# A change to a kernel

A Trainium2 kernel in raw Bass. Each change is traced through the code before it is run; then its result is given, and at the end why.

## The inputs

From the reference program:

~~~python
kernel_name = 'mk_gnn_preln_d2_gnn_r32_9a7814'
~~~

The reference program's inputs, by name, type and shape:

~~~text
x: float32 [50000, 128]
src: int32 [25000]
dst: int32 [25000]
edge_attr_128: float32 [25000, 128]
L0_gnn_W: float32 [128, 128]
L0_gnn_b: float32 [128]
L0_gnn_eps: float32 [1]
L1_gnn_u: float32 [16, 128]
L1_gnn_W1: float32 [128, 512]
L1_gnn_b1: float32 [128]
L1_gnn_W2: float32 [128, 384]
L1_gnn_b2: float32 [128]
~~~

## The kernel

This version passes the check below. Parts that the changes do not touch are left out, as marked.

~~~python
from contextlib import ExitStack
import concourse.bass as bass
from concourse import mybir
ALU = mybir.AluOpType
ACT = mybir.ActivationFunctionType
AX = mybir.AxisListType
F32 = mybir.dt.float32
I32 = mybir.dt.int32
P = 128
ROWS = 4
BATCH = P * ROWS
PAIR = 2 * P
UNROLL = 4
BAND_BELOW = 2
BAND_ABOVE = 2
LN_EPS = 1e-5
class Plan:
    def __init__(self, count, dense0=None, edge0=None):
        self.count, self.dense0, self.edge0 = count, dense0, edge0
        ends = [b + count for b in (dense0, edge0) if b is not None]
        self.steps = max(ends)
    def has_dense(self, s):
        return self.dense0 is not None and self.dense0 <= s < self.dense0 + self.count
    def has_edge(self, s):
        return self.edge0 is not None and self.edge0 <= s < self.edge0 + self.count
    def pattern(self, tick, reach):
        near = []
        for s in range(tick - reach, tick + reach + 1):
            near.append((self.has_dense(s), self.has_edge(s),
                         self.dense0 is not None and s == self.dense0 + self.count - 1,
                         self.edge0 is not None and s == self.edge0 + self.count - 1))
        return near
class Step:
    def __init__(self, plan, turn, slot, known):
        self.plan, self.turn, self.slot, self.known = plan, turn, slot, known
    def at(self, offset):
        s = self.slot + offset
        return Step(self.plan, self.turn + s // UNROLL, s % UNROLL, self.known + offset)
    @property
    def number(self):
        return self.turn * UNROLL + self.slot
    @property
    def dense(self):
        return self.plan.has_dense(self.known)
    @property
    def edge(self):
        return self.plan.has_edge(self.known)
    @property
    def batch(self):
        return self.number - self.plan.dense0
    @property
    def pair(self):
        return self.number - self.plan.edge0
    @property
    def last_batch(self):
        return self.known == self.plan.dense0 + self.plan.count - 1
    @property
    def last_pair(self):
        return self.known == self.plan.edge0 + self.plan.count - 1
def count_before(step, start, per=1):
    return (step.number - start) * per
def uses_of_slot(step, start):
    first = start + (step.known - start) % UNROLL
    return (step.number - first) // UNROLL + 1 if isinstance(step.turn, int) else \
        step.turn + (step.slot - first) // UNROLL + 1
def run_steps(eng, plan, body, reach=5):
    tick, end = -reach, plan.steps + reach
    while tick < end:
        run = tick
        while run < end and plan.pattern(run, reach) == plan.pattern(tick, reach):
            run += 1
        start = tick + (-tick) % UNROLL
        turns = max(0, (run - start) // UNROLL)
        if turns >= 2 and tick >= 0:
            for s in range(tick, start):
                body(Step(plan, s // UNROLL, s % UNROLL, s))
            with eng.Fori(start // UNROLL, start // UNROLL + turns) as turn:
                for slot in range(UNROLL):
                    body(Step(plan, turn, slot, start + slot))
            tick = start + UNROLL * turns
        else:
            body(Step(plan, tick // UNROLL, tick % UNROLL, tick))
            tick += 1
def gnn_kernel(nc, x, src, dst, edge_attr, W0, b0, eps, u, W1, b1, W2, b2, out):
    N, D = x.shape
    E = src.shape[0]
    assert D == P
    n_batch = -(-N // BATCH)
    n_pair = -(-E // PAIR)
# ... lines 90 to 94 left out
    tail_edges = E - (n_pair - 1) * PAIR
    assert P < tail_edges < PAIR
    pad_edges = n_pair * PAIR - E
    x1_dram = nc.dram_tensor("x1_scratch", (N + 2 * P, D), F32, kind="Internal").ap()
    agg_dram = nc.dram_tensor("agg_scratch", (N + 2 * P, D), F32, kind="Internal").ap()
    dst_dram = nc.dram_tensor("dst_padded", (n_pair * PAIR,), I32, kind="Internal").ap()
    src_dram = nc.dram_tensor("src_padded", (n_pair * PAIR,), I32, kind="Internal").ap()
    with ExitStack() as ctx:
        def sb(name, shape, dt=F32):
            return ctx.enter_context(nc.sbuf_tensor(name, shape, dt))
        def sem(name):
            return ctx.enter_context(nc.semaphore(name))
        ident = sb("ident", [P, P])
# ... lines 108 to 116 left out
        dst_f = sb("dst_f", [P, n_pair, 2])
        to_dump = sb("to_dump", [P, n_pair, 2])
        index = sb("index", [P, n_pair, 6], I32)
        same = sb("same", [P, n_pair, 3 * P])
        fast = sb("fast", [1, 1], I32)
        X = sb("X", [P, UNROLL, 8, P])
        H = sb("H", [P, 2, 8, P])
        stats = sb("stats", [P, 2, 8, 6])
        total = sb("total", [P, 2, 8])
# ... lines 126 to 145 left out
        bank = [ctx.enter_context(nc.psum_tensor(f"bank{i}", [P, 4, P], F32)) for i in range(8)]
# ... lines 147 to 153 left out
        brow = H[0:1, 1, 0:2, :]
        pad_dst = sb("pad_dst", [1, pad_edges], I32)
        pad_src = sb("pad_src", [1, pad_edges], I32)
        dump_i = sb("dump_i", [P, 2], I32)
        dump_f = sb("dump_f", [P, 2])
        base_i = sb("base_i", [P, 1], I32)
        base_f = sb("base_f", [P, 1])
        bound = sb("bound", [P, 4])
        ok = sb("ok", [P, 1])
        ones_col = sb("ones_col", [P, 1])
        zero_row = H[:, 0, 1, :]
        with ExitStack() as setup:
            def ssem(name):
                return ctx.enter_context(nc.semaphore(name))
# ... lines 168 to 172 left out
            dump_zeroed = ssem("dump_zeroed")
            consts = ssem("consts")
            dve_consts = ssem("dve_consts")
            pairs_f = ssem("pairs_f")
            turned = ssem("turned")
            w_ready = ssem("w_ready")
            biased = ssem("biased")
            chain = ssem("chain")
            counted = ssem("counted")
            block = setup.enter_context(nc.Block())
            @block.sync
            def _(sp):
                sp.dma_start(w1_in[:, :, :], W1.rearrange("o (c k) -> o c k", c=4)).then_inc(weights_in, 16)
                sp.dma_start(w2_in[:, 0:3, :], W2.rearrange("o (c k) -> o c k", c=3)).then_inc(weights_in, 16)
                sp.dma_start(w0_edge[:, :], W0).then_inc(weights_in, 16)
                with nc.allow_non_contiguous_dma(reason="one vector, a number to a partition"):
                    sp.dma_start(u_col[:, :], u[0:1, :].rearrange("a d -> d a")).then_inc(weights_in, 16)
                sp.dma_start(eps_col[:, :], eps.rearrange("(a d) -> a d", a=1).partition_broadcast(P)).then_inc(weights_in, 16)
                for r in range(ROWS):
                    sp.dma_start(b0_row[:, r, :], b0.rearrange("(a d) -> a d", a=1)).then_inc(rows_in, 16)
                sp.dma_start(brow[:, 0, :], b1.rearrange("(a d) -> a d", a=1)).then_inc(rows_in, 16)
                sp.dma_start(brow[:, 1, :], b2.rearrange("(a d) -> a d", a=1)).then_inc(rows_in, 16)
                sp.dma_start(dst_dram[0:E], dst).then_inc(padded, 16)
                sp.dma_start(src_dram[0:E], src).then_inc(padded, 16)
                sp.wait_ge(pads_ready, 2)
                sp.dma_start(dst_dram[E:n_pair * PAIR], pad_dst[0:1, :]).then_inc(padded, 16)
                sp.dma_start(src_dram[E:n_pair * PAIR], pad_src[0:1, :]).then_inc(padded, 16)
                sp.wait_ge(padded, 64)
                for t, of in enumerate((src_dram, dst_dram)):
                    sp.dma_start(pair_i[t], of.rearrange("(q h e) -> q h e", h=2, e=P)).then_inc(pairs_in, 16)
                sp.wait_ge(dve_consts, 4)
                for h in range(2):
                    sp.dma_start(x1_dram[N + h * P:N + (h + 1) * P, :], zero_row).then_inc(dump_zeroed, 16)
                for h in range(2):
                    sp.dma_start(agg_dram[N + h * P:N + (h + 1) * P, :], zero_row).then_inc(dump_zeroed, 16)
                sp.wait_ge(dump_zeroed, 64)
            @block.gpsimd
            def _(pool):
                nc.gpsimd.iota(pad_dst[:, :], pattern=[[1, pad_edges]], base=N + 2 * P - pad_edges,
                               channel_multiplier=0).then_inc(pads_ready, 1)
                nc.gpsimd.memset(pad_src[:, :], 0).then_inc(pads_ready, 1)
                nc.gpsimd.iota(dump_i[:, :], pattern=[[P, 2]], base=N, channel_multiplier=1).then_inc(consts, 1)
                nc.gpsimd.iota(base_i[:, :], pattern=[[0, 1]], base=0, channel_multiplier=BATCH).then_inc(consts, 1)
                pool.wait_ge(dve_consts, 2)
                nc.gpsimd.affine_select(out=ident[:, :], in_=ident[:, :], compare_op=ALU.not_equal, fill=1.0,
                                        base=0, pattern=[[-1, P]], channel_multiplier=1).then_inc(consts, 1)
                nc.gpsimd.affine_select(out=later[:, :], in_=later[:, :], compare_op=ALU.is_gt, fill=0.0,
                                        base=0, pattern=[[1, PAIR]], channel_multiplier=-1).then_inc(consts, 1)
            @block.tensor
            def _(pe):
                pe.wait_ge(consts, 4)
                pe.wait_ge(weights_in, 80)
                for c in range(4):
                    nc.tensor.transpose(bank[0][:, c, :], w1_in[:, c, :], ident[:, :])
                for c in range(3):
                    last = nc.tensor.transpose(bank[1][:, c, :], w2_in[:, c, :], ident[:, :])
                last.then_inc(turned, 1)
                pe.wait_ge(pairs_f, 2)
                for t in range(2):
                    for h in range(2):
                        last = nc.tensor.transpose(bank[2][:, 2 * t + h, 0:n_pair], pair_f[t][:, h, :],
                                                   ident[0:n_pair, 0:n_pair])
                last.then_inc(turned, 1)
                pe.wait_ge(w_ready, 3)
                pe.wait_ge(rows_in, 16 * (ROWS + 2))
                pe.wait_ge(dve_consts, 5)
                for c, wu in enumerate((w1T[:, 3, :], w2T[:, 2, :])):
                    nc.tensor.matmul(bank[3][:, c, :], u_wide, wu, start=True, stop=False)
                    last = nc.tensor.matmul(bank[3][:, c, :], ones_row[:, :], brow[:, c, :], start=False, stop=True)
                last.then_inc(biased, 1)
                pe.wait_ge(chain, 6)
                nc.tensor.matmul(bank[4][0:1, 0, 0:1], ok[0:n_pair, :], ones_col[0:n_pair, :],
                                 start=True, stop=True).then_inc(counted, 1)
            @block.vector
            def _(dve):
                nc.vector.memset(ident[:, :], 0.0).then_inc(dve_consts, 1)
                nc.vector.memset(later[:, :], 1.0).then_inc(dve_consts, 1)
                nc.vector.memset(ones_col[:, :], 1.0).then_inc(dve_consts, 1)
                nc.vector.memset(zero_row, 0.0).then_inc(dve_consts, 1)
                nc.vector.memset(ones_row[:, :], 1.0).then_inc(dve_consts, 1)
                nc.vector.memset(eps_ln[:, :], LN_EPS).then_inc(dve_consts, 1)
                dve.wait_ge(pairs_in, 32)
                for t in range(2):
                    nc.vector.tensor_copy(pair_f[t], pair_i[t]).then_inc(pairs_f, 1)
                dve.wait_ge(consts, 4)
                nc.vector.tensor_copy(dump_f[:, :], dump_i[:, :]).then_inc(chain, 1)
                nc.vector.tensor_copy(base_f[:, :], base_i[:, :]).then_inc(chain, 1)
                dve.wait_ge(pairs_f, 2)
                nc.vector.tensor_reduce(bound[0:n_pair, 0:1], pair_f[1], AX.XY, ALU.max).then_inc(chain, 1)
                nc.vector.tensor_reduce(bound[0:n_pair, 1:2], pair_f[1], AX.XY, ALU.min).then_inc(chain, 1)
                dve.wait_ge(chain, 4)
                nc.vector.tensor_scalar(bound[0:n_pair, 2:3], bound[0:n_pair, 0:1], base_f[0:n_pair, :],
                                        float((BAND_ABOVE + 1) * BATCH), ALU.subtract, ALU.is_lt).then_inc(chain, 1)
                dve.wait_ge(chain, 5)
                nc.vector.tensor_scalar(bound[0:n_pair, 3:4], bound[0:n_pair, 1:2], base_f[0:n_pair, :],
                                        float(-BAND_BELOW * BATCH), ALU.subtract, ALU.is_ge).then_inc(w_ready, 1)
                dve.wait_ge(w_ready, 1)
                nc.vector.tensor_tensor(ok[0:n_pair, :], bound[0:n_pair, 2:3], bound[0:n_pair, 3:4],
                                        ALU.mult).then_inc(chain, 1)
                dve.wait_ge(weights_in, 80)
                nc.vector.tensor_scalar(u_wide, zero_row, u_col[:, :], None, ALU.add).then_inc(w_ready, 1)
                nc.vector.tensor_scalar(eps_col[:, :], eps_col[:, :], 1.0, None, ALU.add).then_inc(chain, 1)
                dve.wait_ge(turned, 1)
                nc.vector.tensor_copy(w1T[:, :, :], bank[0][:, :, :])
                nc.vector.tensor_copy(w2T[:, :, :], bank[1][:, 0:3, :]).then_inc(w_ready, 1)
                dve.wait_ge(chain, 7)
                nc.vector.tensor_scalar(w0_node[:, :], w0_edge[:, :], eps_col[:, :], None, ALU.mult)
                dve.wait_ge(turned, 2)
                for t in range(2):
                    for h in range(2):
                        nc.vector.tensor_copy(index[:, :, 2 * t + h], bank[2][:, 2 * t + h, 0:n_pair])
                for h in range(2):
                    last = nc.vector.tensor_copy(dst_f[:, :, h], bank[2][:, 2 + h, 0:n_pair])
                last.then_inc(chain, 1)
                dve.wait_ge(chain, 8)
                for h in range(2):
                    nc.vector.tensor_scalar(to_dump[:, :, h], dst_f[:, :, h], -1.0, dump_f[:, h:h + 1],
                                            ALU.mult, ALU.add)
                dve.wait_ge(biased, 1)
                for r in range(2):
                    nc.vector.tensor_copy(c1_row[:, r, :], bank[3][0:1, 0, :])
                for r in range(ROWS):
                    nc.vector.tensor_copy(c2_fill[:, r, :], bank[3][:, 1, :])
                dve.wait_ge(counted, 1)
                nc.vector.tensor_scalar(fast[:, :], bank[4][0:1, 0, 0:1], float(n_pair) - 0.5, None,
                                        ALU.is_ge).then_inc(chain, 1)
                dve.wait_ge(chain, 9)
        def node_rows(table, step):
            if step.last_batch:
                rows = table[N - tail_nodes:N, :].rearrange("(p r) d -> p r d", r=tail_rows)
                return rows, tail_parts, tail_rows
            rows = table[bass.ds(step.batch * BATCH, BATCH), :].rearrange("(p r) d -> p r d", r=ROWS)
            return rows, P, ROWS
        def normalised(step, second):
            lo = 0 if step.dense else 4
            hi = (8 if second else 6) if step.edge else 4
            return lo, hi
        semaphores = {}
        def layer_phase(name, second, fast_plan, slow_plan, fill=False):
            with ExitStack() as scope:
                def psem(what, of=None):
                    key = f"{of or layer}_{what}"
                    if key not in semaphores:
                        semaphores[key] = ctx.enter_context(nc.semaphore(key))
                    return semaphores[key]
# ... lines 318 to 321 left out
                agg_loaded = [psem(f"agg_loaded{i}") for i in range(2)]
                stored = [psem(f"stored{i}") for i in range(2)]
                filled = psem("filled")
                scattered = psem("scattered")
                staged = psem("staged")
                placed = psem("placed")
                same_ready = psem("same_ready")
# ... lines 329 to 350 left out
                n_src = 4 if second else 2
                gather_from = x1_dram if second else x
                scatter_to = agg_dram if second else x1_dram
                def both_plans(eng, program):
                    flag = eng.value_load(fast[0:1, 0:1])
                    if slow_plan is None or fast_plan is None:
                        with eng.If(flag != 0 if slow_plan is None else flag == 0):
                            program(slow_plan or fast_plan)
                    else:
                        with eng.If(flag != 0):
                            program(fast_plan)
                        with eng.Else():
                            program(slow_plan)
                block = scope.enter_context(nc.Block())
                @block.sync
                def _(sp):
                    def program(plan):
                        d0, e0 = plan.dense0, plan.edge0
                        def tick(now):
                            ahead = now.at(3)
                            if ahead.dense:
                                if now.at(-1).dense:
                                    sp.wait_ge(node_out_ready, count_before(now, d0))
                                rows, parts, r = node_rows(x1_dram if second else x, ahead)
                                sp.dma_start(X[0:parts, ahead.slot, 0:r, :], rows).then_inc(x_in[ahead.slot], 16)
                            ahead = now.at(2)
                            if ahead.edge and second:
                                if now.at(-2).edge:
                                    sp.wait_ge(edge_flipped, count_before(now.at(-1), e0))
                                if ahead.last_pair:
                                    first = (n_pair - 1) * PAIR
                                    sp.dma_start(attr[:, ahead.slot, 0, :], edge_attr[first:first + P, :])\
                                      .then_inc(side_in[ahead.slot], 16)
                                    sp.dma_start(attr[0:tail_edges - P, ahead.slot, 1, :],
                                                 edge_attr[first + P:E, :]).then_inc(side_in[ahead.slot], 16)
                                else:
                                    rows = edge_attr[bass.ds(ahead.pair * PAIR, PAIR), :]
                                    sp.dma_start(attr[:, ahead.slot, :, :], rows.rearrange("(h e) d -> e h d", h=2))\
                                      .then_inc(side_in[ahead.slot], 16)
                            if ahead.edge and not second:
                                if now.at(-2).edge:
                                    sp.wait_ge(same_ready, count_before(now.at(-1), e0))
                                row = dst_dram[bass.ds(ahead.pair * PAIR, PAIR)].rearrange("(a e) -> a e", a=1)
                                sp.dma_start(dst_row[:, ahead.slot, :], row.partition_broadcast(P))\
                                  .then_inc(side_in[ahead.slot], 16)
                            if now.dense and not second:
                                rows, parts, r = node_rows(agg_dram, now)
                                sp.dma_start(rows, c2_fill[0:parts, 0:r, :]).then_inc(filled, 16)
                            done = now.at(-1)
                            if done.dense:
                                sp.wait_ge(node_out_ready, count_before(now, d0))
                                rows, parts, r = node_rows(out if second else x1_dram, done)
                                sp.dma_start(rows, node_out[0:parts, done.slot % 2, 0:r, :])\
                                  .then_inc(stored[done.slot % 2], 16)
                            if now.dense and second:
                                if e0 is not None:
                                    last_pair = now.at(BAND_ABOVE - d0 + e0)
                                    sp.wait_ge(scattered, count_before(last_pair.at(1), e0, 32) if last_pair.edge
                                               else 32 * n_pair)
                                if now.at(-2).dense:
                                    sp.wait_ge(z_link, count_before(now.at(-1), d0))
                                rows, parts, r = node_rows(agg_dram, now)
                                sp.dma_start(agg_in[0:parts, now.slot % 2, 0:r, :], rows)\
                                  .then_inc(agg_loaded[now.slot % 2], 16)
                        run_steps(sp, plan, tick)
                        if d0 is not None:
                            for s in range(2):
                                sp.wait_ge(stored[s], 16 * len(range(s, n_batch, 2)))
                            if not second:
                                sp.wait_ge(filled, 16 * n_batch)
                    both_plans(sp, program)
                @block.gpsimd
                def _(pool):
                    def program(plan):
                        d0, e0 = plan.dense0, plan.edge0
                        if e0 is None:
                            return
                        def tick(now):
                            done = now.at(-3 if second else -2)
                            if done.edge:
                                pool.wait_ge(edge_out_ready, count_before(done.at(1), e0))
                                pool.wait_ge(placed, count_before(done.at(1), e0))
                                if done.at(-1).edge:
                                    pool.wait_ge(scattered, count_before(done, e0, 32))
                                if d0 is not None and not second:
                                    reach = e0 - BAND_ABOVE
                                    whole = done.at(-reach)
                                    if whole.dense:
                                        pool.wait_ge(stored[whole.slot % 2], slot2_uses(whole, d0) * 16)
                                        pool.wait_ge(stored[1 - whole.slot % 2], slot2_uses(whole.at(-1), d0) * 16)
                                    else:
                                        for s in range(2):
                                            pool.wait_ge(stored[s], 16 * len(range(s, n_batch, 2)))
                                pool.sem_inc(pool_passed, 1)
                                for h in range(2):
                                    nc.gpsimd.indirect_dma_start(
                                        out=scatter_to[:, :],
                                        out_offset=bass.IndirectOffsetOnAxis(
                                            ap=scatter_at[:, done.slot, h:h + 1], axis=0),
                                        in_=edge_out[:, done.slot % 2, h, :], in_offset=None,
                                        compute_op=ALU.add).then_inc(scattered, 16)
                            ahead = now.at(3)
                            if ahead.edge:
                                pool.wait_ge(staged, count_before(ahead.at(1), e0))
                                if now.at(-1).edge:
                                    pool.wait_ge(h_ready, count_before(now, 0))
                                pool.sem_inc(pool_passed, 1)
                                for c in range(n_src):
                                    nc.gpsimd.indirect_dma_start(
                                        out=X[:, ahead.slot, 4 + c, :], out_offset=None,
                                        in_=gather_from[:, :],
                                        in_offset=bass.IndirectOffsetOnAxis(
                                            ap=gather_at[:, ahead.slot, c:c + 1], axis=0))\
                                        .then_inc(edge_in[ahead.slot], 16)
                        run_steps(pool, plan, tick)
                        pool.wait_ge(scattered, 32 * n_pair)
                    both_plans(pool, program)
                @block.vector
                def _(dve):
                    def program(plan):
                        d0, e0 = plan.dense0, plan.edge0
                        def tick(now):
# ... lines 473 to 482 left out
                            if done.dense and second:
                                dve.wait_ge(agg_loaded[w], slot2_uses(done, d0) * 16)
                                nc.vector.tensor_tensor(node_out[:, w, :, :], bank[6][:, :, :], agg_in[:, w, :, :],
                                                        ALU.add).then_inc(z_link, 1)
                                dve.wait_ge(z_link, count_before(now, d0))
                                nc.vector.scalar_tensor_tensor(out=node_out[:, w, :, :], in0=node_out[:, w, :, :],
# ... lines 489 to 492 left out
                            if older.edge and second:
                                dve.wait_ge(projected, count_before(now.at(-1), e0))
                                if now.at(-4).edge:
                                    dve.wait_ge(scattered, count_before(now.at(-3), e0, 32))
                                nc.vector.tensor_copy(edge_out[:, older.slot % 2, :, :], bank[4][:, 0:2, :])\
                                    .then_inc(edge_out_ready, 1)
                            if done.edge and second:
                                if now.at(-5).edge:
                                    dve.wait_ge(scattered, count_before(now.at(-4), e0, 32))
                                nc.vector.tensor_copy(scatter_at[:, done.slot, :],
                                                      index[:, bass.ds(done.pair, 1), 4:6]
                                                      .rearrange("p a c -> p (a c)")).then_inc(placed, 1)
# ... lines 505 to 548 left out
                            if has_far:
                                dve.wait_ge(stat_link, count_before(far, 0, 3) + 2)
                                nc.vector.scalar_tensor_tensor(out=gap[:, q, lo:hi], in0=gap[:, q, lo:hi],
                                                               scalar=P / 4.0, in1=gap[:, q, lo:hi],
                                                               op0=ALU.mult, op1=ALU.mult).then_inc(stat_link, 1)
                            if compare:
                                nc.vector.tensor_tensor_reduce(masked[:, PAIR:PAIR + P], eq[:, PAIR:], later[:, 0:P],
                                                               1.0, 0.0, ALU.mult, ALU.add, n_later[:, v, 1:2])\
                                    .then_inc(idx_link, 1)
                            if has_far:
                                dve.wait_ge(stat_link, count_before(far.at(1), 0, 3))
                                nc.vector.tensor_tensor(spread[:, q, lo:hi], spread[:, q, lo:hi],
                                                        gap[:, q, lo:hi], ALU.add).then_inc(mv_ready, 1)
                            if compare:
                                dve.wait_ge(idx_link, count_before(near, e0, 3) + 1)
# ... lines 564 to 568 left out
                                nc.vector.reciprocal(rstd[:, q, lo:hi], sd[:, q, lo:hi]).then_inc(rstd_link, 1)
                            if compare:
                                if now.at(-3).edge:
                                    dve.wait_ge(scattered, count_before(now.at(-2), e0, 32))
                                dve.wait_ge(idx_link, count_before(near, e0, 3) + 2)
                                nc.vector.tensor_tensor(scatter_at[:, near.slot, :], moved[:, :], mine, ALU.add)\
                                    .then_inc(placed, 1)
                                nc.vector.tensor_tensor(row, moved[:, :], mine, ALU.add).then_inc(idx_link, 1)
                            if has_far:
                                dve.wait_ge(rstd_link, count_before(far.at(1), 0))
                                nc.vector.scalar_tensor_tensor(out=nmr[:, q, lo:hi], in0=total[:, q, lo:hi],
                                                               scalar=-0.5, in1=rstd[:, q, lo:hi],
                                                               op0=ALU.mult, op1=ALU.mult).then_inc(coef_ready, 1)
                        run_steps(dve, plan, tick)
                    both_plans(dve, program)
                @block.scalar
                def _(act):
                    def program(plan):
                        d0, e0 = plan.dense0, plan.edge0
                        def tick(now):
                            nxt, later_step = now.at(1), now.at(2)
                            w = now.slot % 2
                            def deviation():
                                lo, hi = normalised(later_step, second)
                                r = later_step.slot % 2
                                act.wait_ge(mv_ready, count_before(now.at(3), 0))
                                nc.scalar.activation(sd[:, r, lo:hi], spread[:, r, lo:hi], ACT.Sqrt,
                                                     bias=eps_ln[:, :], scale=1.0 / P).then_inc(sd_ready, 1)
# ... lines 597 to 612 left out
                            def copy_hT():
                                act.wait_ge(flipped, count_before(now.at(1), d0))
                                if now.at(-1).dense:
                                    act.wait_ge(node_made, count_before(now, d0))
                                nc.scalar.copy(hT[:, :, :], bank[w if not second else 5][:, :, :])\
                                    .then_inc(hT_ready, 1)
                            def copy_sumT(of):
                                act.wait_ge(summed, count_before(of.at(1), e0))
                                if of.at(-1).edge:
                                    act.wait_ge(projected, count_before(of, e0))
                                nc.scalar.copy(sumT[:, :, :], bank[3 if second else 2][:, 0:2, :])\
                                    .then_inc(sumT_ready, 1)
                            done = now.at(-1)
                            if not second:
# ... lines 627 to 634 left out
                                if done.edge:
                                    act.wait_ge(projected, count_before(now, e0))
                                    if now.at(-3).edge:
                                        act.wait_ge(scattered, count_before(now.at(-2), e0, 32))
                                    nc.scalar.copy(edge_out[:, done.slot % 2, :, :], bank[3][:, 0:2, :])\
                                        .then_inc(edge_out_ready, 1)
                                if now.edge:
                                    act.wait_ge(same_ready, count_before(now.at(1), e0))
                                    nc.scalar.copy(same[:, bass.ds(now.pair, 1), :].rearrange("p a c -> p (a c)"),
                                                   equal[:, w, :]).then_inc(same_kept, 1)
                                return
                            normalise(0, 3)
                            if now.edge:
                                act.wait_ge(edge_flipped, count_before(now.at(1), e0))
                                if now.at(-1).edge:
                                    act.wait_ge(msg_made, count_before(now, e0))
                                nc.scalar.copy(eT[:, 0:4, :], bank[0][:, :, :])
                                nc.scalar.copy(eT[:, 4:6, :], bank[1][:, 0:2, :]).then_inc(eT_ready, 1)
# ... lines 653 to 674 left out
                            def flip_dense():
                                if now.at(-1).dense:
                                    pe.wait_ge(hT_ready, count_before(now, d0))
                                for r in range(ROWS):
                                    last = nc.tensor.transpose(bank[5 if second else w][:, r, :],
                                                               H[:, w, r, :], ident[:, :])
                                last.then_inc(flipped, 1)
                            def sums(of, lhs, to):
                                if of.at(-1).edge:
                                    pe.wait_ge(sumT_ready, count_before(of, e0))
                                eq = (same[:, bass.ds(of.pair, 1), :].rearrange("p a c -> p (a c)") if second
                                      else equal[:, w, :])
                                nc.tensor.matmul(to[:, 0:2, :].rearrange("p a c -> p (a c)"), lhs[0],
                                                 eq[:, 0:PAIR], start=True, stop=False)
                                nc.tensor.matmul(to[:, 1, :], lhs[1], eq[:, PAIR:], start=False, stop=True)\
                                    .then_inc(summed, 1)
                            def project(of, weight, to):
                                pe.wait_ge(sumT_ready, count_before(of.at(1), e0))
                                if of.at(-1).edge:
                                    pe.wait_ge(edge_out_ready, count_before(of, e0))
                                for h in range(2):
                                    last = nc.tensor.matmul(to[:, h, :], sumT[:, h, :], weight, start=True, stop=True)
                                last.then_inc(projected, 1)
# ... lines 698 to 761 left out
        def slot2_uses(step, start):
            return uses_in_two(step, start)
# ... lines 764 to 768 left out
def uses_in_two(step, start):
    per_turn = UNROLL // 2
    first = start + (step.known - start) % 2
    if isinstance(step.turn, int):
        return (step.number - first) // 2 + 1
    return step.turn * per_turn + (step.slot - first) // 2 + 1
_INS = ['x', 'src', 'dst', 'edge_attr_128', 'L0_gnn_W', 'L0_gnn_b', 'L0_gnn_eps', 'L1_gnn_u',
        'L1_gnn_W1', 'L1_gnn_b1', 'L1_gnn_W2', 'L1_gnn_b2']
def kernel(**inputs):
# ... lines 778 to 783 left out
    for name in _INS:
        a = _np.ascontiguousarray(inputs[name])
        arrays[f"in_{name}_dram"] = a
        args.append(nc.dram_tensor(f"in_{name}_dram", a.shape, _mybir.dt.from_np(a.dtype), kind="ExternalInput").ap())
    x = inputs['x']
    out = nc.dram_tensor("out_0_dram", x.shape, _mybir.dt.from_np(_np.dtype('float32')), kind="ExternalOutput").ap()
# ... lines 790 to 793 left out
~~~

## The check

Each version is built for the chip and then run in the instruction-level simulator with its race detector on. The run must end, and the outputs must be finite and agree with the reference within bounds. A version can fail by a data race, a semaphore race, a deadlock, NaN or inf, wrong values, a read of memory that it has not written, or a refusal by the build. The simulator fills memory that was never written with NaN and refuses most reads of bytes that still belong to an earlier tile.

## Change 1, to the kernel above

~~~diff
--- before.py
+++ after.py
@@ -63,7 +63,7 @@
     first = start + (step.known - start) % UNROLL
     return (step.number - first) // UNROLL + 1 if isinstance(step.turn, int) else \
         step.turn + (step.slot - first) // UNROLL + 1
-def run_steps(eng, plan, body, reach=5):
+def run_steps(eng, plan, body, reach=7):
     tick, end = -reach, plan.steps + reach
     while tick < end:
         run = tick
@@ -95,8 +95,10 @@
     tail_edges = E - (n_pair - 1) * PAIR
     assert P < tail_edges < PAIR
     pad_edges = n_pair * PAIR - E
-    x1_dram = nc.dram_tensor("x1_scratch", (N + 2 * P, D), F32, kind="Internal").ap()
-    agg_dram = nc.dram_tensor("agg_scratch", (N + 2 * P, D), F32, kind="Internal").ap()
+    DUMPS = 4
+    assert n_pair % 2 == 0
+    x1_dram = nc.dram_tensor("x1_scratch", (N + DUMPS * P, D), F32, kind="Internal").ap()
+    agg_dram = nc.dram_tensor("agg_scratch", (N + DUMPS * P, D), F32, kind="Internal").ap()
     dst_dram = nc.dram_tensor("dst_padded", (n_pair * PAIR,), I32, kind="Internal").ap()
     src_dram = nc.dram_tensor("src_padded", (n_pair * PAIR,), I32, kind="Internal").ap()
     with ExitStack() as ctx:
@@ -119,6 +121,7 @@
         index = sb("index", [P, n_pair, 6], I32)
         same = sb("same", [P, n_pair, 3 * P])
         fast = sb("fast", [1, 1], I32)
+        landed = sb("landed", [1, n_pair], I32)
         X = sb("X", [P, UNROLL, 8, P])
         H = sb("H", [P, 2, 8, P])
         stats = sb("stats", [P, 2, 8, 6])
@@ -154,10 +157,14 @@
         brow = H[0:1, 1, 0:2, :]
         pad_dst = sb("pad_dst", [1, pad_edges], I32)
         pad_src = sb("pad_src", [1, pad_edges], I32)
-        dump_i = sb("dump_i", [P, 2], I32)
-        dump_f = sb("dump_f", [P, 2])
+        dump_i = sb("dump_i", [P, DUMPS], I32)
+        dump_f = sb("dump_f", [P, DUMPS])
         base_i = sb("base_i", [P, 1], I32)
         base_f = sb("base_f", [P, 1])
+        least_f = H[0:1, 1, 2, 0:n_pair]
+        overlap = H[0:1, 1, 3, 0:n_pair]
+        extreme = H[0:1, 1, 4:6, 0:n_pair]
+        least_i = H[0:1, 1, 6, 0:n_pair].bitcast(I32)
         bound = sb("bound", [P, 4])
         ok = sb("ok", [P, 1])
         ones_col = sb("ones_col", [P, 1])
@@ -179,6 +186,7 @@
             biased = ssem("biased")
             chain = ssem("chain")
             counted = ssem("counted")
+            table_link = ssem("table_link")
             block = setup.enter_context(nc.Block())
             @block.sync
             def _(sp):
@@ -201,18 +209,21 @@
                 for t, of in enumerate((src_dram, dst_dram)):
                     sp.dma_start(pair_i[t], of.rearrange("(q h e) -> q h e", h=2, e=P)).then_inc(pairs_in, 16)
                 sp.wait_ge(dve_consts, 4)
-                for h in range(2):
+                for h in range(DUMPS):
                     sp.dma_start(x1_dram[N + h * P:N + (h + 1) * P, :], zero_row).then_inc(dump_zeroed, 16)
-                for h in range(2):
+                for h in range(DUMPS):
                     sp.dma_start(agg_dram[N + h * P:N + (h + 1) * P, :], zero_row).then_inc(dump_zeroed, 16)
-                sp.wait_ge(dump_zeroed, 64)
+                sp.wait_ge(dump_zeroed, 2 * DUMPS * 16)
             @block.gpsimd
             def _(pool):
-                nc.gpsimd.iota(pad_dst[:, :], pattern=[[1, pad_edges]], base=N + 2 * P - pad_edges,
+                nc.gpsimd.iota(pad_dst[:, :], pattern=[[1, pad_edges]], base=N + DUMPS * P - pad_edges,
                                channel_multiplier=0).then_inc(pads_ready, 1)
                 nc.gpsimd.memset(pad_src[:, :], 0).then_inc(pads_ready, 1)
-                nc.gpsimd.iota(dump_i[:, :], pattern=[[P, 2]], base=N, channel_multiplier=1).then_inc(consts, 1)
+                nc.gpsimd.iota(dump_i[:, :], pattern=[[P, DUMPS]], base=N, channel_multiplier=1).then_inc(consts, 1)
                 nc.gpsimd.iota(base_i[:, :], pattern=[[0, 1]], base=0, channel_multiplier=BATCH).then_inc(consts, 1)
+                nc.gpsimd.iota(least_i[:, 0::2], pattern=[[32, n_pair // 2]], base=-32, channel_multiplier=0)
+                nc.gpsimd.iota(least_i[:, 1::2], pattern=[[32, n_pair // 2]], base=0,
+                               channel_multiplier=0).then_inc(consts, 1)
                 pool.wait_ge(dve_consts, 2)
                 nc.gpsimd.affine_select(out=ident[:, :], in_=ident[:, :], compare_op=ALU.not_equal, fill=1.0,
                                         base=0, pattern=[[-1, P]], channel_multiplier=1).then_inc(consts, 1)
@@ -220,7 +231,7 @@
                                         base=0, pattern=[[1, PAIR]], channel_multiplier=-1).then_inc(consts, 1)
             @block.tensor
             def _(pe):
-                pe.wait_ge(consts, 4)
+                pe.wait_ge(consts, 5)
                 pe.wait_ge(weights_in, 80)
                 for c in range(4):
                     nc.tensor.transpose(bank[0][:, c, :], w1_in[:, c, :], ident[:, :])
@@ -232,6 +243,11 @@
                     for h in range(2):
                         last = nc.tensor.transpose(bank[2][:, 2 * t + h, 0:n_pair], pair_f[t][:, h, :],
                                                    ident[0:n_pair, 0:n_pair])
+                last.then_inc(turned, 1)
+                pe.wait_ge(chain, 4)
+                for m in range(2):
+                    last = nc.tensor.transpose(bank[4][0:1, 1 + m, 0:n_pair], bound[0:n_pair, m:m + 1],
+                                               ident[0:n_pair, 0:n_pair])
                 last.then_inc(turned, 1)
                 pe.wait_ge(w_ready, 3)
                 pe.wait_ge(rows_in, 16 * (ROWS + 2))
@@ -254,7 +270,7 @@
                 dve.wait_ge(pairs_in, 32)
                 for t in range(2):
                     nc.vector.tensor_copy(pair_f[t], pair_i[t]).then_inc(pairs_f, 1)
-                dve.wait_ge(consts, 4)
+                dve.wait_ge(consts, 5)
                 nc.vector.tensor_copy(dump_f[:, :], dump_i[:, :]).then_inc(chain, 1)
                 nc.vector.tensor_copy(base_f[:, :], base_i[:, :]).then_inc(chain, 1)
                 dve.wait_ge(pairs_f, 2)
@@ -285,9 +301,18 @@
                     last = nc.vector.tensor_copy(dst_f[:, :, h], bank[2][:, 2 + h, 0:n_pair])
                 last.then_inc(chain, 1)
                 dve.wait_ge(chain, 8)
-                for h in range(2):
-                    nc.vector.tensor_scalar(to_dump[:, :, h], dst_f[:, :, h], -1.0, dump_f[:, h:h + 1],
-                                            ALU.mult, ALU.add)
+                for d in range(DUMPS):
+                    of = (slice(None), slice(d // 2, None, 2), d % 2)
+                    nc.vector.tensor_scalar(to_dump[of], dst_f[of], -1.0, dump_f[:, d:d + 1], ALU.mult, ALU.add)
+                dve.wait_ge(turned, 3)
+                nc.vector.tensor_copy(extreme, bank[4][0:1, 1:3, 0:n_pair]).then_inc(table_link, 1)
+                nc.vector.tensor_copy(least_f, least_i).then_inc(table_link, 1)
+                dve.wait_ge(table_link, 2)
+                nc.vector.tensor_tensor(overlap[:, 1:], extreme[:, 1, 1:], extreme[:, 0, 0:n_pair - 1],
+                                        ALU.is_le).then_inc(table_link, 1)
+                dve.wait_ge(table_link, 3)
+                nc.vector.scalar_tensor_tensor(out=landed[:, 1:], in0=overlap[:, 1:], scalar=32.0, in1=least_f[:, 1:],
+                                               op0=ALU.mult, op1=ALU.add)
                 dve.wait_ge(biased, 1)
                 for r in range(2):
                     nc.vector.tensor_copy(c1_row[:, r, :], bank[3][0:1, 0, :])
@@ -322,7 +347,7 @@
                 agg_loaded = [psem(f"agg_loaded{i}") for i in range(2)]
                 stored = [psem(f"stored{i}") for i in range(2)]
                 filled = psem("filled")
-                scattered = psem("scattered")
+                scattered = [psem(f"scattered{i}") for i in range(2)]
                 staged = psem("staged")
                 placed = psem("placed")
                 same_ready = psem("same_ready")
@@ -351,6 +376,11 @@
                 n_src = 4 if second else 2
                 gather_from = x1_dram if second else x
                 scatter_to = agg_dram if second else x1_dram
+                def wait_scattered(eng, step, e0):
+                    eng.wait_ge(scattered[(step.known - e0) % 2], uses_in_two(step, e0) * 32)
+                def wait_all_scattered(eng):
+                    for parity in range(2):
+                        eng.wait_ge(scattered[parity], 32 * (n_pair // 2))
                 def both_plans(eng, program):
                     flag = eng.value_load(fast[0:1, 0:1])
                     if slow_plan is None or fast_plan is None:
@@ -405,8 +435,12 @@
                             if now.dense and second:
                                 if e0 is not None:
                                     last_pair = now.at(BAND_ABOVE - d0 + e0)
-                                    sp.wait_ge(scattered, count_before(last_pair.at(1), e0, 32) if last_pair.edge
-                                               else 32 * n_pair)
+                                    if last_pair.edge:
+                                        if last_pair.at(-1).edge:
+                                            wait_scattered(sp, last_pair.at(-1), e0)
+                                        wait_scattered(sp, last_pair, e0)
+                                    else:
+                                        wait_all_scattered(sp)
                                 if now.at(-2).dense:
                                     sp.wait_ge(z_link, count_before(now.at(-1), d0))
                                 rows, parts, r = node_rows(agg_dram, now)
@@ -430,8 +464,14 @@
                             if done.edge:
                                 pool.wait_ge(edge_out_ready, count_before(done.at(1), e0))
                                 pool.wait_ge(placed, count_before(done.at(1), e0))
-                                if done.at(-1).edge:
-                                    pool.wait_ge(scattered, count_before(done, e0, 32))
+                                if done.at(-2).edge:
+                                    wait_scattered(pool, done.at(-2), e0)
+                                if done.at(-4).edge:
+                                    pool.wait_ge(scattered[(done.known - e0 + 1) % 2],
+                                                 pool.value_load(landed[0:1, bass.ds(done.pair, 1)],
+                                                                 min_val=32, max_val=32 * n_pair))
+                                elif done.at(-1).edge:
+                                    wait_scattered(pool, done.at(-1), e0)
                                 if d0 is not None and not second:
                                     reach = e0 - BAND_ABOVE
                                     whole = done.at(-reach)
@@ -448,7 +488,7 @@
                                         out_offset=bass.IndirectOffsetOnAxis(
                                             ap=scatter_at[:, done.slot, h:h + 1], axis=0),
                                         in_=edge_out[:, done.slot % 2, h, :], in_offset=None,
-                                        compute_op=ALU.add).then_inc(scattered, 16)
+                                        compute_op=ALU.add).then_inc(scattered[(done.known - e0) % 2], 16)
                             ahead = now.at(3)
                             if ahead.edge:
                                 pool.wait_ge(staged, count_before(ahead.at(1), e0))
@@ -463,7 +503,7 @@
                                             ap=gather_at[:, ahead.slot, c:c + 1], axis=0))\
                                         .then_inc(edge_in[ahead.slot], 16)
                         run_steps(pool, plan, tick)
-                        pool.wait_ge(scattered, 32 * n_pair)
+                        wait_all_scattered(pool)
                     both_plans(pool, program)
                 @block.vector
                 def _(dve):
@@ -493,12 +533,12 @@
                             if older.edge and second:
                                 dve.wait_ge(projected, count_before(now.at(-1), e0))
                                 if now.at(-4).edge:
-                                    dve.wait_ge(scattered, count_before(now.at(-3), e0, 32))
+                                    wait_scattered(dve, now.at(-3).at(-1), e0)
                                 nc.vector.tensor_copy(edge_out[:, older.slot % 2, :, :], bank[4][:, 0:2, :])\
                                     .then_inc(edge_out_ready, 1)
                             if done.edge and second:
                                 if now.at(-5).edge:
-                                    dve.wait_ge(scattered, count_before(now.at(-4), e0, 32))
+                                    wait_scattered(dve, now.at(-4).at(-1), e0)
                                 nc.vector.tensor_copy(scatter_at[:, done.slot, :],
                                                       index[:, bass.ds(done.pair, 1), 4:6]
                                                       .rearrange("p a c -> p (a c)")).then_inc(placed, 1)
@@ -569,7 +609,7 @@
                                 nc.vector.reciprocal(rstd[:, q, lo:hi], sd[:, q, lo:hi]).then_inc(rstd_link, 1)
                             if compare:
                                 if now.at(-3).edge:
-                                    dve.wait_ge(scattered, count_before(now.at(-2), e0, 32))
+                                    wait_scattered(dve, now.at(-2).at(-1), e0)
                                 dve.wait_ge(idx_link, count_before(near, e0, 3) + 2)
                                 nc.vector.tensor_tensor(scatter_at[:, near.slot, :], moved[:, :], mine, ALU.add)\
                                     .then_inc(placed, 1)
@@ -635,7 +675,7 @@
                                 if done.edge:
                                     act.wait_ge(projected, count_before(now, e0))
                                     if now.at(-3).edge:
-                                        act.wait_ge(scattered, count_before(now.at(-2), e0, 32))
+                                        wait_scattered(act, now.at(-2).at(-1), e0)
                                     nc.scalar.copy(edge_out[:, done.slot % 2, :, :], bank[3][:, 0:2, :])\
                                         .then_inc(edge_out_ready, 1)
                                 if now.edge:
~~~

### Trace

1. Hunks in order.
- `run_steps` reach goes from 5 to 7.
- `DUMPS = 4` is set, `n_pair` is asserted even, and both DRAM tables grow by 2P rows.
- New SBUF: `landed`, and wider `dump_i` and `dump_f`. New views of `H[0:1, 1, 2..6]`: `least_f`, `overlap`, `extreme`, `least_i`. New semaphore `table_link`.
- Sync zeroes 4+4 dump blocks.
- Pool widens the `dump_i` iota, moves the base of the `pad_dst` iota and adds two on `least_i`, so `consts` totals 5.
- PE adds two transposes into `bank[4][0:1, 1 + m, 0:n_pair]`, with a third `turned`.
- DVE builds `to_dump` per parity, then `extreme`, `overlap`, `landed`.
- `scattered` is split by parity, with helpers. Sync, pool, DVE and ACT waits are rewritten. Pool loads a wait value from `landed`.

2. Do the `consts` counts close? The increments are dump_i, base_i, least_i (odd half), ident and later: 5. PE and DVE both wait for 5. The even-half iota has no increment and sits just before its partner. Both write partition 0, which belongs to one Q7 core, and that core takes instructions in turn. DVE reads `least_i` after `consts` 5. Closed.

3. Are the `least_i` values right? Pair 2i gets 32(i-1) and pair 2i+1 gets 32i. For pair 4 the other parity holds pairs 1 and 3. Least 32 means pair 1 is complete, and one overlap more gives 64, pair 3 complete. For pair 5, least 64 covers pairs 0 and 2, and 96 adds pair 4. The first load is at `done.at(-4).edge`, pair 4, value 32, which meets `min_val=32`. The last odd pair gives at most 32·n_pair/2, below `max_val`.

4. Does the overlap test suffice? `extreme[:, 1, q] <= extreme[:, 0, q-1]` compares min(q) with max(q-1), since `bound` column 0 is max and column 1 is min. When it is false, every row of q lies above every row of q-1, sorted or not. Pair q-2 is awaited by `wait_scattered(pool, done.at(-2), e0)`, and q-3 by the least count. Only q-1 can be in flight, so the skipped accumulate wait covers disjoint node rows.

5. Could dump rows meet? `to_dump` uses `dump_f[:, d]` with d = 2·parity + h, row N + d·P + p. Adjacent pairs use different blocks, and q-2 is awaited. Pads sit in the last pair, which is odd, h=1. Their rows end at N+4P-1, so partition p maps to N+3P+p, its own d=3 row. Unique within each DMA.

6. Do the split counts hold? `uses_in_two` with e0=4 and known=8 gives (8-4)//2+1 = 3: pairs 0, 2, 4. In a loop with turn 2, slot 0: 2·2+(0-4)//2+1 = 3, the same. Pair q-2 finishes before q is issued, so two pairs of one parity never share the count in flight. h=0 and h=1 share it, but waits are multiples of 32, both landed. No ambiguous wait.

7. Are buffer reuses still covered? DVE writes `edge_out` for now-2 and waits for now-4, same slot modulo 2. ACT writes now-1 and waits for now-3. `scatter_at` for now-1 waits for now-5, same slot modulo 4. The `near` form waits for now-3, which fits now+1; `near` itself is defined in omitted lines. Sync awaits `last_pair` and `last_pair.at(-1)`, both parities. Reach 7 covers pool's farthest look in the second layer, now-3-4.

8. Is `landed` ready? It is written by DVE before `fast`, whose increment is awaited as `chain` 9 at the end of the block. DVE is a strict FIFO, and the later Block reads it. Entry 0 is unwritten, but the first entry read is 4. `extreme`, `least_f` and `overlap` are each chained by `table_link`. The H views avoid `brow` (sub-rows 0:2) and `zero_row` (half 0). Placements of `w1_in`, `pair_f` and `u_wide` are in omitted lines.

9. Are the new transposes legal? `bound[0:n_pair, m:m+1]` gives [1, n_pair] with an n_pair square identity, and both columns are awaited by `chain` 4. DVE reaches 4 with no need of `turned`, so there is no cycle. Growth is a few hundred bytes.

10. Who else touches bank 4 during setup? PE later runs `nc.tensor.matmul(bank[4][0:1, 0, 0:1], ...)`. Before it stand `w_ready` 3, `rows_in`, `dve_consts` 5 and `chain` 6. DVE's new read is `tensor_copy(extreme, bank[4][0:1, 1:3, 0:n_pair])`, after `turned` 3. Chain values are dump_f 1, base_f 2, max 3, min 4, bound2 5, ok 6, eps 7, dst_f 8, fast 9. `w_ready` 3 comes with the w2T copy. Both gates of the PE open before DVE reaches the `extreme` copy, which comes after w0_node, four index copies, two dst_f copies and four to_dump operations.

11. Does any line order the `extreme` copy before that matmul? The copy increments `table_link`, on which PE never waits. `biased` orders PE to DVE, for bank 3. In the other direction, DVE waits `counted` only after the copy, before reading column 0. So the matmul write and the DVE read are unordered. Their bytes differ (row 0 against rows 1 and 2), but both lie in bank 4, quadrant 0. The Trainium skill's PSUM page says a TensorE write and a VectorE access in one bank and quadrant collide even at disjoint columns, and asks for guards per bank. With the old code the only DVE access to bank 4 in setup came after `counted`.

12. Other points: `value_load` at a register offset and the number of registers over peeled steps depend on the builder, which the Trainium skill does not state. `fast` is loaded the same way at a fixed place.

13. The scatter protocol traces clean. The fault that stands is the unordered PE write and DVE read of bank 4 in setup. It is an absent order on every schedule, though the actual overlap in time depends on the run, and a byte-level detector would miss it. The forecast is a PSUM bank conflict reported as a data race, with a pass as the chief alternative.

Verdict before the run: it fails with a data race (chance of passing: 40 in 100).

### Result

The version failed with a data race.

~~~text
PsumBankConflict: PSUM bank conflict (core 0): DVE READ(bank4) and the earlier PE WRITE(bank4) both use PSUM bank 4, partitions 0-31, and nothing orders them: the earlier instruction is PE instruction #18 and engine DVE is only synchronized with PE instructions through #13.
Prior Instruction I-121 :  PE Matmult wait:S[chain]>=6 out=[dt.float32@bank4_set:[[512, 1], [1, 1]]] in=[dt.float32@ones_col_set:[[1, 98], [1, 1]], dt.float32@ok_set:[[1, 98], [1, 1]]] start_tensor_calc=True stop_tensor_calc=True tile_size=(128, 32) tile_position=(0, 0)  update:S[counted]++1
Current Instruction I-166 : DVE TensorCopy wait:S[turned]>=3 out=[dt.float32@H_set+1536:[[2048, 1], [128, 2], [1, 98]]] in=[dt.float32@bank4_set+128:[[512, 1], [128, 2], [1, 98]]]  update:S[table_link]++1
~~~

## Trying a fix

Step 11 found this fault. `DVE READ(bank4)` is the `extreme` copy, I-166, and `PE WRITE(bank4)` is the counting matmul, I-121, PE instruction #18. Synchronization through #13 does not include it. The matmul must wait for the copy's increment, `table_link` 1.

~~~diff
--- before.py
+++ after.py
@@ -258,4 +258,5 @@
                 last.then_inc(biased, 1)
                 pe.wait_ge(chain, 6)
+                pe.wait_ge(table_link, 1)
                 nc.tensor.matmul(bank[4][0:1, 0, 0:1], ok[0:n_pair, :], ones_col[0:n_pair, :],
                                  start=True, stop=True).then_inc(counted, 1)
~~~

The wait puts the bank 4 read before the matmul's write, and `counted` orders the later DVE read. No cycle forms: DVE reaches the copy after `turned` 3, which PE has already given, and waits for `biased` and `counted` only later. Later `table_link` increments come from DVE in order. The stopped run left the scatter phases unseen: register-valued waits, overlapping scatters and the views of `H` remain risks, so a pass is only moderately likely. Chance of passing: 69 in 100.

The patched version passed the check.

The run confirms that the fault is cured for the check; the patched version was not run on a chip. The patch keeps the whole change. It gives up only the freedom of the counting matmul to start before the `extreme` copy, and DVE waits for `counted` later in any case. Moving `dve.wait_ge(counted, 1)` ahead of that copy would also order the pair, a place not run.

## Why change 1 failed

The deciding rule is the bank rule of the Trainium skill's PSUM page, which the check applies: two engines in one bank and quadrant need an order, even at disjoint columns. Before the change, the wait for `counted` supplied it.

A chip could be harmed: by that page an overlap raises `PSUM_COLLISION` and can corrupt the read, here the bounds behind `landed`. Whether the two overlap in time was not run.

The trace in hindsight. The forecast was right. Step 11 decided it, on the chain and gate order set out in step 10.

The patched version keeps the parity counts, `landed` and its register-valued wait, so in the simulator the doubts of steps 7 and 8 and the builder doubt of step 12 are settled for these inputs. Nothing there is settled for the chip. Step 7 rested on left-out definitions of `older`, `done` and `near` in the vector program, step 8 on left-out placements such as `w1_in`, and step 12 on how the builder behaves.

To carry over. When a change adds an access to a PSUM bank, list the accesses that other engines make to the same bank and quadrant, later ones in their queues included, and find what orders each with the new one, even at disjoint columns.
